# A change to a kernel

A Trainium2 kernel in raw Bass. Each change is traced through the code before it is run; then its result is given, and at the end why.

## The inputs

From the reference program:

~~~python
kernel_name = 'mk_lm_tower_d2_tok_ids256_r4_f3cadc'
~~~

The reference program's inputs, by name, type and shape:

~~~text
x: int32 [32, 512]
L0_tok_emb_table: float32 [25001, 64]
L0_tok_geo_table: float32 [25001, 64]
L0_tok_visit_table: float32 [25001, 24]
L0_tok_w_item: float32 [64, 64]
L0_tok_b_item: float32 [64]
L0_tok_w_geo: float32 [64, 64]
L0_tok_b_geo: float32 [64]
L0_tok_w_visit: float32 [24, 64]
L0_tok_b_visit: float32 [64]
L0_tok_w_fuse: float32 [192, 64]
L0_tok_b_fuse: float32 [64]
L0_tok_ln_gamma: float32 [64]
L0_tok_ln_beta: float32 [64]
L0_attn_ln1_g: float32 [64]
L0_attn_ln1_b: float32 [64]
L0_attn_mln_g: float32 [64]
L0_attn_mln_b: float32 [64]
L0_attn_w_in: float32 [64, 256]
L0_attn_conv_w: float32 [4, 128]
L0_attn_conv_b: float32 [128]
L0_attn_w_xproj: float32 [128, 100]
L0_attn_w_dt: float32 [4, 128]
L0_attn_b_dt: float32 [128]
L0_attn_A_log: float32 [128, 48]
L0_attn_D: float32 [128]
L0_attn_w_out: float32 [128, 64]
L0_attn_ln2_g: float32 [64]
L0_attn_ln2_b: float32 [64]
L0_attn_fc1_w: float32 [64, 128]
L0_attn_bn1_s: float32 [128]
L0_attn_bn1_b: float32 [128]
L0_attn_Wr: float32 [128, 128]
L0_attn_Wi: float32 [128, 128]
L0_attn_rb: float32 [128]
L0_attn_ib: float32 [128]
L0_attn_fc2_w: float32 [128, 64]
L0_attn_bn2_s: float32 [64]
L0_attn_bn2_b: float32 [64]
L0_ffn_sW1: float32 [64, 64]
L0_ffn_sb1: float32 [64]
L0_ffn_sW2: float32 [64, 128]
L0_ffn_sb2: float32 [128]
L0_ffn_sW3: float32 [128, 64]
L0_ffn_sb3: float32 [64]
L0_ffn_eW1: float32 [4, 64, 128]
L0_ffn_eb1: float32 [4, 128]
L0_ffn_eW2: float32 [4, 128, 64]
L0_ffn_eb2: float32 [4, 64]
L0_ffn_eW3: float32 [4, 64, 64]
L0_ffn_eb3: float32 [4, 64]
L0_ffn_gW: float32 [64, 4]
L0_ffn_gb: float32 [4]
L1_attn_edge_index: int32 [2, 16384]
L1_attn_edge_attr: float32 [16384, 3]
L1_attn_Wq: float32 [64, 64]
L1_attn_bq: float32 [64]
L1_attn_Wk: float32 [64, 64]
L1_attn_bk: float32 [64]
L1_attn_Wv: float32 [64, 64]
L1_attn_bv: float32 [64]
L1_attn_Wo: float32 [64, 64]
L1_attn_bo: float32 [64]
L1_attn_We: float32 [3, 8]
L1_attn_be: float32 [8]
L1_ffn_router_w: float32 [8, 64]
L1_ffn_w1: float32 [8, 64, 64]
L1_ffn_b1: float32 [8, 64]
L1_ffn_w2: float32 [8, 64, 64]
L1_ffn_b2: float32 [8, 64]
~~~

## The kernel

This version passes the check below. Parts that the changes do not touch are left out, as marked.

~~~python
from contextlib import ExitStack
import concourse.bass as bass
from concourse import mybir
F32 = mybir.dt.float32
BF16 = mybir.dt.bfloat16
I32 = mybir.dt.int32
ALU = mybir.AluOpType
ACT = mybir.ActivationFunctionType
AX = mybir.AxisListType
P = 128
SEQS, L, D = 32, 512, 64
C = L // P
G = SEQS * C
# ... lines 14 to 16 left out
DIN, DST, DTR = 128, 48, 4
CONV = 4
FD = 128
HEADS, HD = 8, 8
# ... lines 21 to 23 left out
ds = bass.ds
class Count:
    def __init__(self, base=0):
        self.base, self.n = base, 0
    def up(self):
        self.n += 1
        return 1
    @property
    def value(self):
        return self.base + self.n
def past(n):
    return n + 1
# ... lines 36 to 41 left out
def renew(nc):
    with nc.Block() as block:
        @block.sync
        def _(sp):
            numbers = sorted(nc.released_uncleared_semaphores)
            sp.sem_clear(range(numbers[0], numbers[-1] + 1))
def rows3(tile, g0, n):
    return tile[:, ds(g0, n), :]
def layer_norm(nc, name, src, dst, eps, gamma=None, beta=None):
    W = 16
    steps = G // W
    with ExitStack() as ctx:
# ... lines 54 to 61 left out
        spread = ctx.enter_context(nc.semaphore(f"{name}_spread"))
# ... lines 63 to 107 left out
def load(nc, name, pairs, gpsimd_pairs=()):
    with ExitStack() as ctx:
        landed = ctx.enter_context(nc.semaphore(f"{name}_landed"))
        block = ctx.enter_context(nc.Block())
        @block.sync
        def _(sp):
            for dst, src in pairs[::2]:
                sp.dma_start(dst, src).then_inc(landed, 16)
            sp.wait_ge(landed, 16 * len(pairs))
        @block.scalar
        def _(act):
            for dst, src in pairs[1::2]:
                act.dma_start(dst, src).then_inc(landed, 16)
# ... lines 121 to 126 left out
class Slots:
    def __init__(self, unroll, first, start, stop, last, count=SEQS):
        self.unroll, self.first, self.start, self.last, self.count = unroll, first, start, last, count
        self.turns = (stop - start) // unroll
    def run(self, eng, slot):
        for k in range(self.first, self.start):
            slot(0, k)
        with eng.Fori(0, self.turns) as i:
            for k in range(self.start, self.start + self.unroll):
                slot(i, k)
        for k in range(self.start + self.turns * self.unroll, self.last):
            slot(0, k)
    def live(self, i, k):
        return not isinstance(i, int) or 0 <= k < self.count
    def before(self, i, k):
        return max(0, min(k, self.count)) if isinstance(i, int) else i * self.unroll + k
    def through(self, i, k):
        return self.before(i, k + 1)
    def round_of(self, i, k):
        return i + k // self.unroll
def wait(eng, sem, n):
    if not isinstance(n, int) or n > 0:
        eng.wait_ge(sem, past(n))
def embed(nc, w, H):
    with ExitStack() as ctx:
# ... lines 152 to 165 left out
        at = [sb(f"at{p}", [P, C], I32) for p in range(2)]
# ... lines 167 to 192 left out
        with ExitStack() as run:
            sems = []
            def sem(name):
                sems.append(run.enter_context(nc.semaphore(name)))
                return sems[-1]
# ... lines 198 to 206 left out
            projected, gelus, fused, stored = sem("projected"), sem("gelus"), sem("fused"), sem("stored")
            landed = [sem(f"edge_landed{p}") for p in range(2)]
            fix_step, matched, shrunk = sem("edge_fix_step"), sem("edge_matched"), sem("edge_shrunk")
            arm(nc, sems)
# ... lines 211 to 214 left out
            def _(pool):
                def slot(i, k):
                    if live(i, k + 1):
# ... lines 218 to 220 left out
                        nc.gpsimd.tensor_copy(at[p][:], rows_at[:, ds(before(i, k + 1) * C, C)]).then_inc(at_ready, 1)
# ... lines 222 to 231 left out
            def _(pe):
                def slot(i, k):
                    p, q = k % 2, (k + 1) % 2
                    if live(i, k):
# ... lines 236 to 240 left out
                        nc.tensor.matmul(ps_vh[:], w_visit[:], visitT[p][:], start=True, stop=True).then_inc(projected, 1)
                    if live(i, k + 1):
                        pe.wait_ge(gathered[q], pipe.round_of(i, k + 1) * (16 * C) + 16 * C)
                        pe.sem_inc(passed, 1)
                        for c in range(C):
                            nc.tensor.transpose(ps_pair[:, c * P:(c + 1) * P], rows[q][:, c, 0:P], w["ident"][:])
                        for c in range(C):
                            last = nc.tensor.transpose(ps_visit[:, c * P:(c + 1) * P], rows[q][:, c, P:ROW],
                                                       w["ident"][:])
# ... lines 250 to 262 left out
            def _(vec):
                def search(i, k):
                    n, p = before(i, k), k % 2
                    wait(vec, landed[p], (pipe.round_of(i, k) + 1) * 16)
# ... lines 267 to 269 left out
                    vec.tensor_tensor(fixed[:], target[p][:], wrapped[:], ALU.add).then_inc(fix_step, 1)
# ... lines 271 to 276 left out
                    vec.tensor_reduce(w["last_of"][:, ds(n * C, C)], match[:], AX.X, ALU.max).then_inc(shrunk, 1)
                def slot(i, k):
                    if live(i, k + 1):
                        q = (k + 1) % 2
                        wait(vec, turned, through(i, k + 1))
                        wait(vec, projected, before(i, k))
# ... lines 283 to 290 left out
            def _(act):
                def slot(i, k):
                    p, q = k % 2, (k + 1) % 2
                    if live(i, k):
                        wait(act, projected, through(i, k))
                        wait(act, fused, before(i, k - 1))
                        nc.scalar.activation(pair_h[p][:], ps_ph[:], ACT.Gelu, bias=b_pair[:])
                        nc.scalar.activation(visit_h[p][0:D, :], ps_vh[:], ACT.Gelu, bias=b_visit[:]).then_inc(gelus, 1)
                    if live(i, k + 1):
                        wait(act, turned, through(i, k + 1))
                        nc.scalar.activation(visitT[q][:], ps_visit[:], ACT.Copy).then_inc(visit_copied, 1)
                    if live(i, k - 1):
                        wait(act, fused, through(i, k - 1))
                        act.sem_inc(passed, 1)
                        nc.scalar.activation(rows3(H, before(i, k - 1) * C, C), ps_fuse[:], ACT.Gelu).then_inc(stored, 1)
                pipe.run(act, slot)
            @block.sync
            def _(sp):
                def slot(i, k):
                    if live(i, k + 1):
# ... lines 311 to 313 left out
                        edges = ds(before(i, k + 1) * EDGE_STEP, EDGE_STEP)
# ... lines 315 to 317 left out
        layer_norm(nc, "tok_ln", H, H, 1e-5, gamma, beta)
        with ExitStack() as run:
# ... lines 320 to 322 left out
            def _(vec):
                W = 16
                with vec.Fori(0, G // W) as k:
                    vec.tensor_tensor(rows3(H, k * W, W), rows3(H, k * W, W),
                                      keep[:, ds(k * W, W)].unsqueeze(2).to_broadcast([P, W, D]),
                                      ALU.mult).then_inc(masked, 1)
                    vec.wait_ge(masked, k * 2 + 1)
                    vec.tensor_tensor(rows3(H, k * W, W), rows3(H, k * W, W), rows3(emb, k * W, W),
                                      ALU.add).then_inc(masked, 1)
def move(nc, name, dst, src):
    with ExitStack() as ctx:
        moved = ctx.enter_context(nc.semaphore(f"{name}_moved"))
        block = ctx.enter_context(nc.Block())
        @block.sync
        def _(sp):
            sp.dma_start(dst, src).then_inc(moved, 16)
            sp.wait_ge(moved, 16)
# ... lines 340 to 346 left out
def mamba_inputs(nc, w, H, X, scr):
    with ExitStack() as ctx:
# ... lines 349 to 352 left out
        w_in = sb("pre_w_in", [D, 2 * DIN])
        w_bc = sb("pre_w_bc", [DIN, 2 * DST])
        w_dtin = sb("pre_w_dtin", [DIN, DTR])
        w_dt = sb("pre_w_dt", [DTR, DIN])
        taps = sb("pre_taps", [DIN, CONV])
        conv_b = sb("pre_conv_b", [DIN, 1])
        dt_b = sb("pre_dt_b", [DIN, 1])
        load(nc, "pre_w", [
            (norms[0][:], spread_row(w["L0_attn_ln1_g"])), (norms[1][:], spread_row(w["L0_attn_ln1_b"])),
            (norms[2][:], spread_row(w["L0_attn_mln_g"])), (norms[3][:], spread_row(w["L0_attn_mln_b"])),
            (w_in[:], w["L0_attn_w_in"]), (w_bc[:], w["L0_attn_w_xproj"][:, DTR:]),
            (w_dtin[:], w["L0_attn_w_xproj"][:, 0:DTR]), (w_dt[:], w["L0_attn_w_dt"]),
            (taps[:], w["conv_taps"]), (conv_b[:], column(w["L0_attn_conv_b"])),
            (dt_b[:], column(w["L0_attn_b_dt"]))])
        layer_norm(nc, "ln_x", H, X, 1e-5)
        layer_norm(nc, "ln_1", X, T, 1e-3, norms[0], norms[1])
        layer_norm(nc, "ln_2", T, T, 1e-3, norms[2], norms[3])
        s = Stage(nc, ctx, "pre")
        cur = s.two("cur", [P, C, D])
        mT = s.one("mT", [D, L])
        conv = s.one("conv", [DIN, L])
        u, gate, delta = s.two("u", [DIN, L]), s.two("gate", [DIN, L]), s.two("delta", [DIN, L])
        parts = s.two("parts", [2 * DST, 3, L], BF16)
# ... lines 376 to 382 stand in the diff
        gated, u_ready, xdbl, dt_copied = (s.counter(n) for n in ("gated", "u_ready", "xdbl", "dt_copied"))
        dt_spread, soft_step, softened = s.counter("dt_spread"), s.counter("soft_step"), s.counter("softened")
        soft_max, delta_ready = s.counter("soft_max"), s.counter("delta_ready")
        high, rest_ready, mid, split = (s.counter(n) for n in ("high", "rest_ready", "mid", "split"))
# ... lines 387 to 393 stand in the diff
        @block.gpsimd
        def _(pool):
            def slot(i, k):
                if live(i, k + 1):
                    wait(pool, turned, before(i, k))
                    nc.gpsimd.tensor_copy(cur[(k + 1) % 2][:], rows3(T, before(i, k + 1) * C, C)).then_inc(cur_ready, 1)
            pipe.run(pool, slot)
        @block.tensor
# ... lines 402 to 432 stand in the diff
            def convolve(i, k):
                wait(vec, projected, through(i, k))
                wait(vec, u_ready, before(i, k))
                step = Count(before(i, k) * (CONV - 1))
                xm = ps_xm[k % 2]
                vec.tensor_scalar(conv[:], xm[:], taps[:, CONV - 1:CONV], None, ALU.mult).then_inc(tap_done, step.up())
                for tap in range(CONV - 2, -1, -1):
                    lag = CONV - 1 - tap
                    wait(vec, tap_done, step.value)
                    done = vec.scalar_tensor_tensor(conv[:, lag:], xm[:, 0:L - lag], taps[:, tap:tap + 1],
                                                    conv[:, lag:], ALU.mult, ALU.add)
                    if tap:
                        done.then_inc(tap_done, step.up())
# ... lines 446 to 451 stand in the diff
                    nc.vector.tensor_copy(mT[:], ps_m[:]).then_inc(m_copied, 1)
                if live(i, k):
# ... lines 454 to 505 stand in the diff
            def slot(i, k):
                if live(i, k):
                    wait(sp, gated, through(i, k))
                    sp.sem_inc(passed, 1)
                    sp.dma_start(scr["gate"][:, ds(before(i, k), 1), :], gate[k % 2][:].unsqueeze(1)).then_inc(saved[k % 2], 16)
# ... lines 511 to 524 stand in the diff
NR = 12
ROUNDS = DST // NR
PAIRS = SEQS // 2
AHEAD = 8
LOG_EPS = -27.631021115928547
def selective_scan(nc, w, X, scr):
    with ExitStack() as ctx:
        s = Stage(nc, ctx, "scan")
        GROUP = 3
        RING = 2 * GROUP
        A = s.one("A", [DIN, DST])
        skip, w_out = s.one("skip", [DIN, 1]), s.one("w_out", [DIN, D])
        sel_f = s.one("sel_f", [3 * NR, NR, P])
        sel = s.one("sel", [3 * NR, NR, P], BF16)
        ones, bias = s.one("ones", [P, L]), s.one("bias", [P, 1])
        load(nc, "scan_w", [(A[:], w["L0_attn_A_log"]), (skip[:], column(w["L0_attn_D"])),
                            (w_out[:], w["L0_attn_w_out"]), (sel_f[:], w["scan_select"])])
        pair_shape = [DIN, 2, L]
        delta, u, gate = s.two("delta", pair_shape), s.two("u", pair_shape), s.one("gate", pair_shape)
        bc = s.two("bc", [3 * NR, 2 * ROUNDS, 2, L], BF16)
        du, after = s.two("du", pair_shape), s.two("after", pair_shape)
# ... lines 546 to 550 left out
        ps_b = s.banks("ps_b", pair_shape)
        ps_c, ps_y = s.bank("ps_c", pair_shape), s.bank("ps_y", pair_shape)
        ps_o = ps_c[:, 0, :].rearrange("p (g d) -> p g d", d=D)
        passed, a_step, loaded, gate_in = (s.counter(n) for n in ("passed", "a_step", "loaded", "gate_in"))
# ... lines 555 to 557 left out
        y_taken, y_gated, projected, added = (s.counter(n) for n in ("y_taken", "y_gated", "projected", "added"))
        block = s.block()
        pipe = Slots(2, -1, 1, PAIRS - 1, PAIRS + 1, PAIRS)
        live, before, through = pipe.live, pipe.before, pipe.through
# ... lines 562 to 569 left out
        def _(sp):
            def slot(i, k):
                if live(i, k + 1):
# ... lines 573 to 576 left out
                    sp.dma_start(delta[p][:], scr["delta"][:, ds(pair * 2, 2), :]).then_inc(loaded, 16)
                    sp.dma_start(u[p][:], scr["u"][:, ds(pair * 2, 2), :]).then_inc(loaded, 16)
                    for part in range(3):
                        for half in range(2):
                            src = scr["bc"][half * DST:(half + 1) * DST, part, ds(pair * 2, 2), :]
                            sp.dma_start(bc[p][part * NR:(part + 1) * NR, half * ROUNDS:(half + 1) * ROUNDS],
                                         src.rearrange("(j r) s t -> r j (s t)", r=NR)
                                         .rearrange("r j (s t) -> r j s t", s=2)).then_inc(loaded, 16)
                if live(i, k):
                    wait(sp, y_gated, before(i, k))
                    sp.sem_inc(passed, 1)
                    sp.dma_start(gate[:], scr["gate"][:, ds(before(i, k) * 2, 2), :]).then_inc(gate_in, 16)
            pipe.run(sp, slot)
        @block.tensor
        def _(pe):
            def spread(dst, p, r, j, half):
                for s in range(2):
                    last = nc.tensor.matmul(dst[:, s, :], sel[:, r, :], bc[p][:, ds(half * ROUNDS + j, 1), s, :],
                                            start=True, stop=True)
                return last
            def output(i, k):
# ... lines 598 to 601 left out
                last.then_inc(projected, 1)
            def slot(i, k):
# ... lines 604 to 612 left out
                def y_item(r, j, first=False, final=False):
                    pe.wait_ge(weighted, done(item(i, k, j, r)))
                    for s in range(2):
                        last = nc.tensor.matmul(ps_y[:, s, :], w["ident"][:], ch[r % 2][:, s, :],
# ... lines 617 to 659 left out
        def _(act):
            def slot(i, k):
                if live(i, k):
                    act.wait_ge(loaded, past(through(i, k) * (16 * LOADS)))
                    act.wait_ge(prepared, past(through(i, k) * 3))
                    with act.Fori(0, ROUNDS) as j:
                        for r0 in range(0, NR, GROUP):
                            for r in range(r0, r0 + GROUP):
# ... lines 668 to 670 left out
                                nc.scalar.activation(decay[r % RING][:, :, 1:], delta[k % 2][:, :, 1:], ACT.Exp,
                                                     scale=A[:, ds(j * NR + r, 1)]).then_inc(decayed, 1)
                            for r in range(r0, r0 + GROUP):
# ... lines 674 to 676 left out
                                nc.scalar.activation(guard[r % RING][:], after[k % 2][:], ACT.Sigmoid,
                                                     scale=A[:, ds(j * NR + r, 1)], bias=bias[:]).then_inc(guarded, 1)
            act.sem_inc(decayed, AHEAD)
            act.sem_inc(guarded, AHEAD)
            nc.scalar.activation(A[:], A[:], ACT.Exp).then_inc(a_step, 1)
# ... lines 682 to 684 left out
        def _(pool):
# ... lines 686 to 691 left out
            def gate_output(i, k):
                wait(pool, y_taken, through(i, k))
                wait(pool, gate_in, through(i, k) * 16)
                nc.gpsimd.tensor_tensor(y[:], y[:], gate[:], ALU.mult).then_inc(y_gated, 1)
# ... lines 696 to 709 left out
        def _(vec):
            def prepare(i, k):
# ... lines 712 to 715 left out
                for s in range(2):
                    vec.tensor_tensor_scan(after[p][:, s, L - 2::-1], ones[:, 0:L - 1], delta[p][:, s, L - 1:0:-1],
                                           0.0, ALU.mult, ALU.add).then_inc(prepared, 1)
                vec.tensor_tensor(du[p][:], delta[p][:], u[p][:], ALU.mult).then_inc(prepared, 1)
            def take_y(i, k):
                vec.wait_ge(summed, done(through(i, k) * DST - 1))
                wait(vec, projected, before(i, k))
                vec.scalar_tensor_tensor(y[:], u[k % 2][:], skip[:], ps_y[:], ALU.mult, ALU.add).then_inc(y_taken, 1)
            def add_output(i, k):
                wait(vec, projected, through(i, k))
                pair = before(i, k)
                vec.tensor_tensor(rows3(X, pair * (2 * C), 2 * C), rows3(X, pair * (2 * C), 2 * C), ps_o,
                                  ALU.add).then_inc(added, 1)
            def slot(i, k):
# ... lines 730 to 732 left out
                def scan(r, j):
# ... lines 734 to 737 left out
                    vec.tensor_tensor_scan(h[r % 2][:].rearrange("p s t -> p (s t)"),
                                           decay[r % RING][:].rearrange("p s t -> p (s t)"),
                                           ps_b[r % 2][:].rearrange("p s t -> p (s t)"),
                                           0.0, ALU.mult, ALU.add).then_inc(scanned, 1)
# ... lines 742 to 802 left out
class Stage:
    def __init__(self, nc, ctx, name):
        self.nc, self.ctx, self.name, self.sems = nc, ctx, name, []
# ... lines 806 to 809 left out
    def bank(self, name, shape, dt=F32):
        return self.ctx.enter_context(self.nc.psum_tensor(f"{self.name}_{name}", shape, dt))
    def banks(self, name, shape, dt=F32):
        return [self.bank(f"{name}{p}", shape, dt) for p in range(2)]
    def counter(self, name):
        self.sems.append(self.ctx.enter_context(self.nc.semaphore(f"{self.name}_{name}")))
        return self.sems[-1]
    def counters(self, name):
        return [self.counter(f"{name}{p}") for p in range(2)]
# ... lines 819 to 821 left out
def fourier_mixer(nc, w, H):
    with ExitStack() as ctx:
# ... lines 824 to 857 left out
        cur = s.two("cur", [P, C, D])
        ps_a, ps_b = s.banks("ps_a", [P, L]), s.banks("ps_b", [P, L])
        ps_c, ps_d = s.banks("ps_c", [P, C, FD]), s.banks("ps_d", [P, L])
        passed, ready = s.counter("passed"), s.counter("ready")
# ... lines 862 to 882 left out
                        last = nc.tensor.transpose(ps_a[p][0:D, c * P:(c + 1) * P], cur[p][:, c, :], w["ident"][:])
# ... lines 884 to 961 left out
def router(nc, w, name, T, xT, route_w, experts):
    with ExitStack() as ctx:
        s = Stage(nc, ctx, f"{name}_route")
        logits = route_w["logits"]
        cur = s.two("cur", [P, C, D])
# ... lines 967 to 969 left out
        passed, ready = s.counter("passed"), s.counter("ready")
        cur_ready, turned = s.counters("cur_ready"), s.counters("turned")
        kept, copied = s.counters("kept"), s.counters("copied")
        scored, saved = s.counters("scored"), s.counters("saved")
# ... lines 974 to 989 left out
                        last = nc.tensor.transpose(ps_t[p][:, c * P:(c + 1) * P], cur[p][:, c, :], w["ident"][:])
# ... lines 991 to 1092 left out
GATE_ROWS = 2 * PART_ROW + E1
def gate_parts(nc, name, comb, parts, experts, ones):
    with ExitStack() as ctx:
        rest = ctx.enter_context(nc.sbuf_tensor(f"{name}_rest", [P, G, experts], F32))
        step = ctx.enter_context(nc.semaphore(f"{name}_step"))
# ... lines 1098 to 1113 left out
def expert_ffn(nc, w, H):
    with ExitStack() as outer:
# ... lines 1116 to 1127 left out
        with ExitStack() as ctx:
# ... lines 1129 to 1153 left out
            cur = s.two("cur", [P, C, GATE_ROWS])
# ... lines 1155 to 1170 left out
            passed, ready = s.counter("passed"), s.counter("ready")
# ... lines 1172 to 1174 left out
            spread, gated = s.counter("spread"), s.counter("gated")
# ... lines 1176 to 1190 left out
            def _(pe):
                def layer_1(i, k, n):
                    items = (n,) if n == E0 else (n, n + 1)
# ... lines 1194 to 1197 left out
                    for n in items:
                        up = slice(D, P) if n % 2 else slice(0, D)
# ... lines 1200 to 1225 left out
                        last = nc.tensor.transpose(ps_t[:, c * P:(c + 1) * P], cur[k % 2][:, c, :], w["ident"][:])
# ... lines 1227 to 1277 left out
            def _(act):
                def act_1(i, k, n):
                    wait(act, first, before(i, k) * N1 + n + 1)
                    if n == E0:
                        to, bias = s1[k % 2][:], sb1[:]
                    else:
                        to, bias = h1[n % 2][n // 2][:], eb1[:, n:n + 1]
                    m = D if n == E0 else P
                    nc.scalar.activation(to, ps_1[(k * N1 + n) % 2][0:m, :], ACT.Relu, bias=bias).then_inc(first_act, 1)
                def act_2(i, k, n):
# ... lines 1288 to 1290 left out
                    to, bias = (h2[n][k % 2], eb2[:, n:n + 1]) if n < 2 else (s2[k % 2], sb2[:])
# ... lines 1292 to 1309 left out
            def _(vec):
                def gate(i, k, q):
# ... lines 1312 to 1329 left out
def edge_bias(nc, w, bias_scr):
    with ExitStack() as ctx:
# ... lines 1332 to 1334 left out
        last, found = s.one("last", [P, C]), s.one("found", [P, C])
        at = s.one("at", [P, C], I32)
        attr = s.one("attr", [P, C, 3])
        we, be = s.one("we", [P, 3, HEADS]), s.one("be", [P, HEADS])
        value, term = s.one("value", [P, HEADS, C]), s.one("term", [P, HEADS, C])
        parts, rest = s.one("parts", [HEADS * C, 3, P], BF16), s.one("rest", [HEADS * C, P])
# ... lines 1341 to 1346 left out
        turned, high, rest_ready, mid = s.counter("turned"), s.counter("high"), s.counter("rest_ready"), s.counter("mid")
# ... lines 1348 to 1393 left out
            nc.tensor.transpose(ps_v[:], value[:].rearrange("p h c -> p (h c)"), w["ident"][:]).then_inc(turned, 1)
# ... lines 1395 to 1400 left out
PARTS = 3
# ... lines 1402 to 1406 left out
def edge_attention(nc, w, H):
# ... lines 1408 to 1417 left out
    with ExitStack() as ctx:
# ... lines 1419 to 1447 left out
        cur = s.one("cur", [P, C, D])
        parts, rest = s.one("parts", [P, PARTS, L], BF16), s.one("rest", [P, L])
# ... lines 1450 to 1459 left out
        ps_m = s.bank("ps_m", [P, L])
        passed, ready = s.counter("passed"), s.counter("ready")
# ... lines 1462 to 1478 left out
        pipe = Slots(UNROLL, -1, 4, SEQS - 2, SEQS + 4)
        live, before, through, round_of = pipe.live, pipe.before, pipe.through, pipe.round_of
# ... lines 1481 to 1553 left out
                    last = nc.tensor.transpose(ps_m[:, c * P:(c + 1) * P], o_rows[quad][:, c * P:(c + 1) * P], w["ident"][:])
# ... lines 1555 to 1572 left out
                            last = nc.tensor.transpose(ps_m[0:D, c * P:(c + 1) * P], cur[:, c, :], w["ident"][:])
# ... lines 1574 to 1583 left out
                        nc.tensor.transpose(ps_m[0:ROWS, 0:P], peaks[(k - 1) % UNROLL][:], w["ident"][:]).then_inc(pk_done, 1)
# ... lines 1585 to 1618 left out
        def _(act):
# ... lines 1620 to 1623 left out
            def slot(i, k):
                for step in range(STEPS):
# ... lines 1626 to 1637 left out
                    if live(i, k - 2):
# ... lines 1639 to 1643 left out
                        nc.scalar.activation(probs[quad][:, h, c:c + 2, :], ps_col[n % 2][:], ACT.Exp).then_inc(powered, 1)
                    if step == 5 and live(i, k + 1):
                        wait(act, qk_rest, through(i, k + 1))
                        nc.scalar.activation(parts[:, 1, :], rest[:], ACT.Copy).then_inc(qk_mid, 1)
                    if step == 7 and live(i, k - 1):
                        wait(act, pk_rest, through(i, k - 1))
                        nc.scalar.activation(peak_parts[:, 1, :], peak_rest[:], ACT.Copy).then_inc(pk_mid, 1)
            pipe.run(act, slot)
        @block.vector
        def _(vec):
            def normalise(i, k, quad):
# ... lines 1655 to 1661 left out
                vec.tensor_tensor(o_norm[:, :, quad, :].rearrange("p c (h x) -> p c h x", x=HD), o[:, :, :, 0:HD],
                                  share[:].unsqueeze(3).to_broadcast([P, C, QUAD, HD]), ALU.mult).then_inc(normed, 1)
            def slot(i, k):
                for step in range(STEPS):
# ... lines 1666 to 1672 left out
                    if step == 0 and live(i, k - 4):
                        wait(vec, out_done, through(i, k - 4))
                        g0 = before(i, k - 4) * C
                        vec.tensor_tensor(rows3(H, g0, C), rows3(H, g0, C),
                                          ps_m[:, 0:C * D].rearrange("p (c d) -> p c d", d=D), ALU.add).then_inc(added, 1)
                    if step == 2 and live(i, k + 1):
                        wait(vec, turned, through(i, k + 1))
                        wait(vec, v_done, before(i, k + 1))
                        nc.vector.tensor_copy(xT[0:D, :], ps_m[0:D, :]).then_inc(x_copied, 1)
                    if step == 4 and live(i, k + 1):
                        wait(vec, qk_high, through(i, k + 1))
                        wait(vec, qk_low, before(i, k + 1))
                        vec.tensor_tensor(rest[:], ps_m[:], parts[:, 0, :], ALU.subtract).then_inc(qk_rest, 1)
                    if step == 6 and live(i, k + 1):
                        wait(vec, qk_mid, through(i, k + 1))
                        vec.tensor_tensor(parts[:, 2, :], rest[:], parts[:, 1, :], ALU.subtract).then_inc(qk_low, 1)
# ... lines 1689 to 1707 left out
                    if step == 14 and live(i, k - 3):
                        wait(vec, n_turned, through(i, k - 3))
                        wait(vec, out_done, before(i, k - 3))
                        nc.vector.tensor_copy(oT[0:D, :], ps_m[0:D, :]).then_inc(n_copied, 1)
            vec.tensor_scalar(wqk[:, 0:D], wqk[:, 0:D], HD ** -0.5, None, ALU.mult).then_inc(ready, 1)
            pipe.run(vec, slot)
def gelu_experts(nc, w, H):
    pairs = E1 // 2
    with ExitStack() as outer:
# ... lines 1717 to 1730 left out
        with ExitStack() as ctx:
# ... lines 1732 to 1746 left out
            cur = s.two("cur", [P, C, GATE_ROWS])
            gT = s.two("gT", [GATE_ROWS, L])
            gb = s.two("gb", [GATE_ROWS, L], BF16)
            gb_ready, ready = s.counter("gb_ready"), s.counter("ready")
            h = [s.two(f"h{q}", [P, L]) for q in range(pairs)]
            hg = [s.two(f"hg{q}", [P, L]) for q in range(pairs)]
            ps_t = s.bank("ps_t", [GATE_ROWS, L])
            ps_1, ps_g = s.banks("ps_1", [P, L]), s.banks("ps_g", [P, L])
            ps_e = s.bank("ps_e", [P, L])
            ps_o = s.bank("ps_o", [P, C, D])
# ... lines 1757 to 1763 left out
            spread, gated = s.counter("spread"), s.counter("gated")
            out_done, added = s.counter("out_done"), s.counter("added")
            block = s.block()
            pipe = Slots(2, -1, 2, SEQS - 1, SEQS + 1)
            live, before, through = pipe.live, pipe.before, pipe.through
            @block.gpsimd
            def _(pool):
                def slot(i, k):
                    if live(i, k + 1):
                        wait(pool, first, before(i, k) * pairs)
                        nc.gpsimd.tensor_copy(x[(k + 1) % 2][:], xT[:, ds(before(i, k + 1) * L, L)]).then_inc(x_ready, 1)
                        wait(pool, turned, before(i, k))
                        nc.gpsimd.tensor_copy(cur[(k + 1) % 2][:], gates[:, ds(before(i, k + 1) * C, C), :]).then_inc(cur_ready, 1)
                pipe.run(pool, slot)
            @block.tensor
            def _(pe):
                def first_layers(i, k, q):
# ... lines 1781 to 1784 left out
                    for u in range(2):
                        up = slice(u * D, (u + 1) * D)
                        nc.tensor.matmul(ps_1[u][:], w1[up, q // 2, :], x[k % 2][up, :],
                                         start=True, stop=True).then_inc(first, 1)
                def spread_gates(i, k, q):
                    wait(pe, gated, before(i, k) * pairs + q - 1)
# ... lines 1791 to 1794 left out
                def turn_gates(i, k, tiles):
# ... lines 1796 to 1799 left out
                    for c in tiles:
                        last = nc.tensor.transpose(ps_t[:, c * P:(c + 1) * P], cur[k % 2][:, c, :], w["ident"][:])
                    if C - 1 in tiles:
                        last.then_inc(turned, 1)
                def output_halves(i, k):
                    wait(pe, gated, through(i, k) * pairs)
# ... lines 1806 to 1843 left out
                pe.wait_ge(ready, past(1))
                pipe.run(pe, slot)
            @block.scalar
            def _(act):
                def slot(i, k):
                    for q in range(pairs):
                        if live(i, k):
                            wait(act, first, before(i, k) * pairs + q + 1)
                            if q == 0:
                                wait(act, gated, before(i, k - 1) * pairs)
                            nc.scalar.activation(h[q][k % 2][:], ps_1[q % 2][:], ACT.Gelu, bias=b1[:, q:q + 1]).then_inc(gelus, 1)
                        if q == 1 and live(i, k - 1):
                            wait(act, halved, through(i, k - 1))
                            wait(act, out_done, before(i, k - 1))
                            nc.scalar.activation(halves[:], ps_e[:], ACT.Copy).then_inc(halves_ready, 1)
                    if live(i, k + 1):
                        wait(act, gT_ready, through(i, k + 1))
                        wait(act, spread, before(i, k) * pairs)
                        nc.scalar.activation(gb[(k + 1) % 2][:], gT[(k + 1) % 2][:], ACT.Copy).then_inc(gb_ready, 1)
                pipe.run(act, slot)
            @block.vector
            def _(vec):
                def slot(i, k):
                    if live(i, k):
                        for q in range(pairs):
                            wait(vec, spread, before(i, k) * pairs + q + 1)
                            wait(vec, gelus, before(i, k) * pairs + q + 1)
                            if q == 0:
                                wait(vec, halved, before(i, k - 1))
                            vec.tensor_tensor(hg[q][k % 2][:], h[q][k % 2][:], ps_g[q % 2][:], ALU.mult).then_inc(gated, 1)
                    if live(i, k + 1):
                        wait(vec, turned, through(i, k + 1))
                        wait(vec, halved, before(i, k))
                        nc.vector.tensor_copy(gT[(k + 1) % 2][:], ps_t[:]).then_inc(gT_ready, 1)
                    if live(i, k - 1):
                        wait(vec, out_done, through(i, k - 1))
                        g0 = before(i, k - 1) * C
# ... lines 1881 to 1887 stand in the diff
        ident = ctx.enter_context(nc.sbuf_tensor("ident", [P, P], F32))
# ... lines 1889 to 1910 stand in the diff
            @block.sync
            def _(sp):
                sp.dma_start(out.rearrange("b (c p) d -> p (b c) d", p=P), H[:]).then_inc(written, 16)
                sp.wait_ge(written, 16)
def layouts(inputs):
    import numpy as np
    a = {}
    for name, x in inputs.items():
        a[name] = np.ascontiguousarray(np.asarray(x))
    ids = a.pop("x")
    a["ids"] = np.ascontiguousarray(ids.reshape(G, P).T)
    a["table"] = np.concatenate([a.pop("L0_tok_emb_table"), a.pop("L0_tok_geo_table"), a.pop("L0_tok_visit_table")], axis=1)
    a["conv_taps"] = np.ascontiguousarray(a.pop("L0_attn_conv_w").T)
    a["scan_select"] = np.tile(np.repeat(np.eye(NR, dtype=np.float32)[:, :, None], P, axis=2), (3, 1, 1))
    a["eb1_columns"] = np.ascontiguousarray(a.pop("L0_ffn_eb1").T)
    a["eb2_columns"] = np.ascontiguousarray(a.pop("L0_ffn_eb2").reshape(E0 // 2, P).T)
    a["router_columns"] = np.ascontiguousarray(a.pop("L1_ffn_router_w").T)
# ... lines 1928 to 1933 left out
    a["edge_bases"] = (EDGE_STEP * np.arange(SEQS, dtype=np.float32)).reshape(1, SEQS)
# ... lines 1935 to 1952 left out
def kernel(**inputs):
# ... lines 1954 to 1957 left out
    w = {n: nc.dram_tensor(f"in_{n}", a.shape, mybir.dt.from_np(a.dtype), kind="ExternalInput").ap() for n, a in arrays.items()}
    out = nc.dram_tensor("out", (SEQS, L, D), F32, kind="ExternalOutput").ap()
    program(nc, w, out)
    r = _run(nc, [{f"in_{n}": a for n, a in arrays.items()}], core_ids=[0])
    return r.results[0]["out"]
~~~

## The check

Each version is built for the chip and then run in the instruction-level simulator with its race detector on. The run must end, and the outputs must be finite and agree with the reference within bounds. A version can fail by a data race, a semaphore race, a deadlock, NaN or inf, wrong values, a read of memory that it has not written, or a refusal by the build. The simulator fills memory that was never written with NaN and refuses most reads of bytes that still belong to an earlier tile. The race detector takes semaphore waits and drains, with what follows from them, as order. Queue order serves between TensorE's matmuls and transposes, except in the row-tile case below; on another engine it does not order a compute instruction's write after an earlier compute instruction's read, whatever the distance. It also counts as data races, when nothing orders them, two engines on one PSUM bank and 32-partition quadrant, reads included; two matmuls from different row tiles of one tiling mode into one bank and quadrant; and two Pool instructions in which different Q7 cores both read or both write the same 16 partitions, the cores being counted from each operand's start partition. A wait on an engine's compute instruction covers its earlier compute instructions. Most reads of SBUF or PSUM bytes last written under another tensor's name are refused, padding included.

## Change 1, to the kernel above

~~~diff
--- before.py
+++ after.py
@@ -376,7 +376,7 @@
         rest, dts = s.one("rest", [2 * DST, L]), s.one("dts", [DTR, L])
         size, soft = s.one("size", [DIN, L]), s.one("soft", [DIN, L])
         ps_m = s.bank("ps_m", [D, L])
-        ps_xm, ps_res = s.banks("ps_xm", [DIN, L]), s.bank("ps_res", [DIN, L])
+        ps_xm, ps_res = s.banks("ps_xm", [DIN, L]), s.banks("ps_res", [DIN, L])
         ps_bc, ps_dt, ps_delta = s.bank("ps_bc", [2 * DST, L]), s.bank("ps_dt", [DTR, L]), s.bank("ps_delta", [DIN, L])
         passed, cur_ready, turned, m_copied = (s.counter(n) for n in ("passed", "cur_ready", "turned", "m_copied"))
         projected, tap_done, convolved = s.counter("projected"), s.counter("tap_done"), s.counter("convolved")
@@ -387,7 +387,7 @@
         saved = s.counters("saved")
         block = s.block()
         SAVES = 4
-        pipe = Slots(2, -1, 2, SEQS - 1, SEQS + 1)
+        pipe = Slots(2, -1, 3, SEQS - 1, SEQS + 2)
         live, before, through = pipe.live, pipe.before, pipe.through
         def is_saved(eng, i, k):
             wait(eng, saved[k % 2], pipe.round_of(i, k) * (16 * SAVES))
@@ -402,31 +402,33 @@
         def _(pe):
             def slot(i, k):
                 if live(i, k + 1):
+                    q = (k + 1) % 2
                     wait(pe, cur_ready, through(i, k + 1))
                     wait(pe, m_copied, before(i, k + 1))
                     pe.sem_inc(passed, 1)
                     for c in range(C):
-                        last = nc.tensor.transpose(ps_m[:, c * P:(c + 1) * P], cur[(k + 1) % 2][:, c, :], w["ident"][:])
+                        last = nc.tensor.transpose(ps_m[:, c * P:(c + 1) * P], cur[q][:, c, :], w["ident"][:])
                     last.then_inc(turned, 1)
                 if live(i, k - 1):
-                    wait(pe, dt_copied, through(i, k - 1))
-                    wait(pe, delta_ready, before(i, k - 1))
+                    wait(pe, u_ready, through(i, k - 1))
+                    wait(pe, dt_copied, before(i, k - 1))
+                    wait(pe, rest_ready, before(i, k - 1))
                     pe.sem_inc(passed, 1)
-                    nc.tensor.matmul(ps_delta[:], w_dt[:], dts[:], start=True, stop=True).then_inc(dt_spread, 1)
+                    nc.tensor.matmul(ps_dt[:], w_dtin[:], u[(k - 1) % 2][:], start=True, stop=True)
+                    nc.tensor.matmul(ps_bc[:], w_bc[:], u[(k - 1) % 2][:], start=True, stop=True).then_inc(xdbl, 1)
                 if live(i, k + 1):
                     wait(pe, m_copied, through(i, k + 1))
                     wait(pe, convolved, before(i, k))
-                    wait(pe, gated, before(i, k + 1))
+                    wait(pe, gated, before(i, k))
                     pe.sem_inc(passed, 1)
-                    nc.tensor.matmul(ps_xm[(k + 1) % 2][:], w_in[:, 0:DIN], mT[:], start=True, stop=True)
-                    nc.tensor.matmul(ps_res[:], w_in[:, DIN:], mT[:], start=True, stop=True).then_inc(projected, 1)
-                if live(i, k):
-                    wait(pe, u_ready, through(i, k))
-                    wait(pe, dt_copied, before(i, k))
-                    wait(pe, rest_ready, before(i, k))
+                    nc.tensor.matmul(ps_xm[q][:], w_in[:, 0:DIN], mT[:], start=True, stop=True)
+                    nc.tensor.matmul(ps_res[q][:], w_in[:, DIN:], mT[:], start=True, stop=True).then_inc(projected, 1)
+                if live(i, k - 1):
+                    wait(pe, dt_copied, through(i, k - 1))
+                    wait(pe, soft_step, before(i, k - 1) * 2)
+                    wait(pe, soft_max, before(i, k - 1))
                     pe.sem_inc(passed, 1)
-                    nc.tensor.matmul(ps_dt[:], w_dtin[:], u[k % 2][:], start=True, stop=True)
-                    nc.tensor.matmul(ps_bc[:], w_bc[:], u[k % 2][:], start=True, stop=True).then_inc(xdbl, 1)
+                    nc.tensor.matmul(ps_delta[:], w_dt[:], dts[:], start=True, stop=True).then_inc(dt_spread, 1)
             pipe.run(pe, slot)
         @block.vector
         def _(vec):
@@ -446,6 +448,11 @@
                     else:
                         done.then_inc(convolved, 1)
             def slot(i, k):
+                if live(i, k - 2):
+                    wait(vec, dt_spread, through(i, k - 2))
+                    wait(vec, delta_ready, before(i, k - 2))
+                    wait(vec, soft_step, before(i, k - 2) * 2 + 1)
+                    vec.tensor_scalar(size[:], ps_delta[:], dt_b[:], 0.0, ALU.add, ALU.max).then_inc(soft_max, 1)
                 if live(i, k + 1):
                     wait(vec, turned, through(i, k + 1))
                     wait(vec, projected, before(i, k + 1))
@@ -454,52 +461,47 @@
                     convolve(i, k)
                 if live(i, k - 1):
                     p = (k - 1) % 2
+                    wait(vec, xdbl, through(i, k - 1))
+                    wait(vec, dt_spread, before(i, k - 1))
+                    nc.vector.tensor_copy(dts[:], ps_dt[:]).then_inc(dt_copied, 1)
+                if live(i, k - 2):
+                    wait(vec, softened, through(i, k - 2))
+                    wait(vec, soft_max, through(i, k - 2))
+                    is_saved(vec, i, k - 2)
+                    vec.tensor_tensor(delta[k % 2][:], size[:], soft[:], ALU.add).then_inc(delta_ready, 1)
+                if live(i, k - 1):
                     wait(vec, high, through(i, k - 1))
                     wait(vec, split, before(i, k - 1))
                     vec.tensor_tensor(rest[:], ps_bc[:], parts[p][:, 0, :], ALU.subtract).then_inc(rest_ready, 1)
-                    wait(vec, softened, before(i, k - 1))
-                    wait(vec, dt_spread, through(i, k - 1))
-                    wait(vec, delta_ready, before(i, k - 1))
-                    wait(vec, soft_step, before(i, k - 1) * 2 + 1)
-                    vec.tensor_scalar(size[:], ps_delta[:], dt_b[:], 0.0, ALU.add, ALU.max).then_inc(soft_max, 1)
                     wait(vec, mid, through(i, k - 1))
                     vec.tensor_tensor(parts[p][:, 2, :], rest[:], parts[p][:, 1, :], ALU.subtract).then_inc(split, 1)
-                if live(i, k):
-                    wait(vec, xdbl, through(i, k))
-                    wait(vec, dt_spread, before(i, k))
-                    nc.vector.tensor_copy(dts[:], ps_dt[:]).then_inc(dt_copied, 1)
-                if live(i, k - 1):
-                    wait(vec, softened, through(i, k - 1))
-                    wait(vec, soft_max, through(i, k - 1))
-                    is_saved(vec, i, k - 1)
-                    vec.tensor_tensor(delta[p][:], size[:], soft[:], ALU.add).then_inc(delta_ready, 1)
             pipe.run(vec, slot)
         @block.scalar
         def _(act):
             def slot(i, k):
+                if live(i, k - 2):
+                    wait(act, dt_spread, through(i, k - 2))
+                    wait(act, delta_ready, before(i, k - 2))
+                    step = Count(before(i, k - 2) * 2)
+                    nc.scalar.activation(soft[:], ps_delta[:], ACT.Abs, bias=dt_b[:]).then_inc(soft_step, step.up())
+                    wait(act, soft_step, step.value)
+                    nc.scalar.activation(soft[:], soft[:], ACT.Exp, scale=-1.0).then_inc(soft_step, step.up())
+                    wait(act, soft_step, step.value)
+                    nc.scalar.activation(soft[:], soft[:], ACT.Ln, bias=1.0).then_inc(softened, 1)
+                if live(i, k):
+                    wait(act, projected, through(i, k))
+                    is_saved(act, i, k)
+                    nc.scalar.activation(gate[k % 2][:], ps_res[k % 2][:], ACT.Silu).then_inc(gated, 1)
+                    wait(act, convolved, through(i, k))
+                    wait(act, xdbl, before(i, k - 1))
+                    nc.scalar.activation(u[k % 2][:], conv[:], ACT.Silu, bias=conv_b[:]).then_inc(u_ready, 1)
                 if live(i, k - 1):
                     q = (k - 1) % 2
                     wait(act, xdbl, through(i, k - 1))
                     is_saved(act, i, k - 1)
                     nc.scalar.activation(parts[q][:, 0, :], ps_bc[:], ACT.Copy).then_inc(high, 1)
-                if live(i, k):
-                    wait(act, projected, through(i, k))
-                    is_saved(act, i, k)
-                    nc.scalar.activation(gate[k % 2][:], ps_res[:], ACT.Silu).then_inc(gated, 1)
-                    wait(act, convolved, through(i, k))
-                    wait(act, xdbl, before(i, k - 1))
-                    nc.scalar.activation(u[k % 2][:], conv[:], ACT.Silu, bias=conv_b[:]).then_inc(u_ready, 1)
-                if live(i, k - 1):
                     wait(act, rest_ready, through(i, k - 1))
                     nc.scalar.activation(parts[q][:, 1, :], rest[:], ACT.Copy).then_inc(mid, 1)
-                    wait(act, dt_spread, through(i, k - 1))
-                    wait(act, delta_ready, before(i, k - 1))
-                    step = Count(before(i, k - 1) * 2)
-                    nc.scalar.activation(soft[:], ps_delta[:], ACT.Abs, bias=dt_b[:]).then_inc(soft_step, step.up())
-                    wait(act, soft_step, step.value)
-                    nc.scalar.activation(soft[:], soft[:], ACT.Exp, scale=-1.0).then_inc(soft_step, step.up())
-                    wait(act, soft_step, step.value)
-                    nc.scalar.activation(soft[:], soft[:], ACT.Ln, bias=1.0).then_inc(softened, 1)
             pipe.run(act, slot)
         @block.sync
         def _(sp):
@@ -511,14 +513,15 @@
                     wait(sp, u_ready, through(i, k))
                     sp.sem_inc(passed, 1)
                     sp.dma_start(scr["u"][:, ds(before(i, k), 1), :], u[k % 2][:].unsqueeze(1)).then_inc(saved[k % 2], 16)
+                if live(i, k - 2):
+                    wait(sp, delta_ready, through(i, k - 2))
+                    sp.sem_inc(passed, 1)
+                    sp.dma_start(scr["delta"][:, ds(before(i, k - 2), 1), :], delta[k % 2][:].unsqueeze(1)).then_inc(saved[k % 2], 16)
                 if live(i, k - 1):
                     p = (k - 1) % 2
                     wait(sp, split, through(i, k - 1))
                     sp.sem_inc(passed, 1)
                     sp.dma_start(scr["bc"][:, :, ds(before(i, k - 1), 1), :], parts[p][:].unsqueeze(2)).then_inc(saved[p], 16)
-                    wait(sp, delta_ready, through(i, k - 1))
-                    sp.sem_inc(passed, 1)
-                    sp.dma_start(scr["delta"][:, ds(before(i, k - 1), 1), :], delta[p][:].unsqueeze(1)).then_inc(saved[p], 16)
             pipe.run(sp, slot)
             for p in range(2):
                 sp.wait_ge(saved[p], past(16 * SAVES * (SEQS // 2)))
@@ -1881,7 +1884,7 @@
                         vec.tensor_tensor(rows3(H, g0, C), rows3(H, g0, C), ps_o[:], ALU.add).then_inc(added, 1)
                 nc.vector.tensor_copy(pick_b[:], pick[:]).then_inc(ready, 1)
                 pipe.run(vec, slot)
-def program(nc, w, out):
+def program(nc, w, out, upto=99, since=0):
     with ExitStack() as ctx:
         w["gathered"] = [ctx.enter_context(nc.semaphore(f"gathered{n}")) for n in range(3)]
         w["last_of"] = ctx.enter_context(nc.sbuf_tensor("last_of", [P, SEQS * C], F32))
@@ -1889,22 +1892,30 @@
         load(nc, "consts", [(ident[:], w["identity"])])
         w["ident"] = ident
         H = ctx.enter_context(nc.sbuf_tensor("H", [P, G, D], F32))
-        embed(nc, w, H)
+        if since:
+            load(nc, 'since', [(H[:], w['H_in'])])
+        else:
+            embed(nc, w, H)
         scr = {n: nc.dram_tensor(f"scratch_{n}", shape, dt).ap() for n, shape, dt in (
             ("H", (P, G, D), F32), ("gate", (DIN, SEQS, L), F32), ("u", (DIN, SEQS, L), F32),
             ("delta", (DIN, SEQS, L), F32), ("bc", (2 * DST, 3, SEQS, L), BF16))}
-        move(nc, "spill", scr["H"], H[:])
-        mamba_inputs(nc, w, H, H, scr)
-        selective_scan(nc, w, H, scr)
+        if upto >= 1 and since < 1:
+            move(nc, "spill", scr["H"], H[:])
+            mamba_inputs(nc, w, H, H, scr)
+            selective_scan(nc, w, H, scr)
         w["scr_H"] = scr["H"]
-        renew(nc)
-        fourier_mixer(nc, w, H)
-        renew(nc)
-        expert_ffn(nc, w, H)
-        renew(nc)
-        edge_attention(nc, w, H)
-        renew(nc)
-        gelu_experts(nc, w, H)
+        if upto >= 2 and since < 2:
+            renew(nc)
+            fourier_mixer(nc, w, H)
+        if upto >= 3 and since < 3:
+            renew(nc)
+            expert_ffn(nc, w, H)
+        if upto >= 4 and since < 4:
+            renew(nc)
+            edge_attention(nc, w, H)
+        if upto >= 5:
+            renew(nc)
+            gelu_experts(nc, w, H)
         with ExitStack() as run:
             written = run.enter_context(nc.semaphore("written"))
             block = run.enter_context(nc.Block())
~~~

### Trace

1. Hunks in order.
- PSUM: `ps_res` goes from one bank to two, `ps_res[0]` and `ps_res[1]`.
- Pipeline: `Slots(2, -1, 3, SEQS - 1, SEQS + 2)` replaces start 2 and last SEQS + 1.
- PE: the x-projection (`ps_dt`, `ps_bc`) moves to item k-1 before the `w_in` matmuls. The `ps_delta` matmul moves after them, still on item k-1. The `gated` wait loosens from `before(i, k + 1)` to `before(i, k)`.
- Vector: `soft_max` and the `delta` add move to item k-2, and the `dts` copy moves to item k-1.
- Scalar: Abs/Exp/Ln moves to the slot's head on item k-2. The gate and `u` activations come next, then the parts of item k-1.
- SP: the save of `delta` moves to item k-2, between the `u` save and the `bc` save.
- `program`: gains `upto` and `since`, defaulting to 99 and 0.

2. PSUM space. `ps_m` takes 1 bank, `ps_xm` 2, `ps_res` 2, and `ps_bc`, `ps_dt`, `ps_delta` 1 each, which makes 8. Each is 512 fp32 = 2048 bytes per partition, one bank. The Trainium skill's PSUM page gives 8 banks per partition, so the sum fits exactly. `ident` and `H`, which live outside, are SBUF.

3. Slot arithmetic. Turns = (31 - 3) // 2 = 14. The prologue runs k = -1, 0, 1, 2. The loop runs k = 3 and 4 with i = 0..13, covering items 3..30. The epilogue runs 31, 32, 33. The last `live(i, k - 2)` is k = 33, item 31. In the loop the smallest item is k-2 = 1 and the largest is k+1 = 31, so always-true `live` is right there. `round_of(i, 3)` is i + 1 and the item is 2i + 3, whose half is i + 1. Parity and round agree.

4. Is `ps_res[q]` overwritten too soon? The matmul of item k+1 waits `gated` at `before(i, k)`, so items up to k-1 have been read. Item k-1 is the last user of that bank. `ps_xm[q]` has `convolved` at `before(i, k)`, the same distance. Both close on those waits.

5. Are `ps_dt` and `ps_bc` safe? For item k-1 PE waits `dt_copied` at `before(i, k - 1)` and `rest_ready` at `before(i, k - 1)`. The subtract behind `rest_ready` itself waited `high`, so the scalar read of `ps_bc` is covered too. `u[(k - 1) % 2]` is ready by `u_ready`, and its overwrite waits `xdbl` at `before(i, k - 1)`, item k-2. Ordered.

6. `ps_delta` has two readers. Scalar's Abs reads it. Vector's max waits `soft_step` at `before(i, k - 2) * 2 + 1`, so the Abs of that same item is finished before the read begins. PE's next write waits `soft_step` at `before * 2` and `soft_max` at `before`, so both reads of the previous item are over. `size` and `soft` are rewritten only after `delta_ready` of the previous item. No bank collision here.

7. `dts` is rewritten after `dt_spread` at `before(i, k - 1)`. `rest` is rewritten after `split`, which follows `mid`, the scalar read of it. `mT` is rewritten after `projected` at `before(i, k + 1)`. All closed.

8. Now the saves. `is_saved` waits `saved[k % 2]` for `round_of * (16 * SAVES)`, that is 64 per earlier item of the same parity. One item's four saves are gate, u, bc and delta. When does SP issue each now? For item j: gate and u in slot j, bc in slot j+1, delta in slot j+2. Slot j+2 is also the slot of gate(j+2), which has the same parity. Does the order inside that slot matter?

9. SP by hand, from the printed lines:
- Slot 0: gate(0), u(0) on `saved[0]`: 32.
- Slot 1: gate(1), u(1) on `saved[1]`; bc(0) on `saved[0]`: 48.
- Slot 2: first `wait(sp, gated, through(i, k))`, that is three gates done, then gate(2), then `u_ready` and u(2). Only after these come `wait(sp, delta_ready, through(i, k - 2))` and delta(0).

So before SP passes the `gated` wait of slot 2, `saved[0]` can hold at most 48 counts over its armed base.

10. Scalar in slot 2: it runs Abs/Exp/Ln for item 0. Then come `wait(act, projected, through(i, k))` and `is_saved(act, i, k)` with k = 2. The round is 2 // 2 = 1, so the wait is for 64 counts (65 with `past`) on `saved[0]`. The third `gated` increment sits on the activation after that wait. It needs delta(0) saved; delta(0) sits behind SP's wait for the third `gated`. That is a cycle.

11. Can anything else feed `saved[0]`? Only SP's four DMAs increment it, each by 16. Item 1's use `saved[1]`. Could the base hide 16 counts? `past(n)` adds 1 only, and the closing `past(16 * SAVES * (SEQS // 2))` uses the same base. Since n = 64 is a positive int, `wait` does not skip it. SP executes its waits in program order, so the delta DMA cannot be issued past a blocked wait.

12. The old order did not have this: delta(k-1) went out in slot k, so item 0's four saves were issued in slot 1, before slot 2's gate wait.

13. Does the machine reach this point? Slots -1..1 need only `is_saved` with round 0, where n = 0 skips. Vector slot 2 waits `softened` for item 0, which scalar gives before it stalls, and `is_saved` for item 0 skips, so `delta_ready` rises. Vector itself then stalls at `high` for item 1, issued by scalar after its gate. The stall is at item 2 on every schedule.

14. The `program` edit: with `upto=99, since=0` every stage runs, `w['H_in']` is never touched, and the call `program(nc, w, out)` still fits.

15. Forecast: steps 4 to 7 leave no race before the stall. The cycle of steps 9 and 10, scalar on `saved[0]` and SP on `gated`, is certain in the last prologue slot of `mamba_inputs`. The run should stop there as a deadlock.

Verdict before the run: it deadlocks (chance of passing: 2 in 100).

### Result

The version deadlocked.

~~~text
DeadlockException: Deadlock detected!
simulate(): machine quiescent with 6 timeline(s) still parked — deadlock:
  Core 0: ACT waits for SP, SP waits for ACT.
  The program has branches, so an instruction said to be still to come may never run.
  Core 0: ACT is stuck at I-1942 (Activation, kernel.py:494): pre_saved0 (Sem169) is 49 and must be >= 65. SP I-2087 (DMACopy, kernel.py:512) would add 16, but comes 1 instruction after I-2086, where SP is stuck; 8 more instructions would add to it.
  Core 0: SP is stuck at I-2086 (EventSemaphore, just before kernel.py:512): pre_gated (Sem156) is 3 and must be >= 4. ACT I-1942 (Activation, kernel.py:494) would add 1, but ACT is stuck at it; 3 more instructions would add to it.
  Core 0: PE is stuck at I-1622 (RegisterAlu, just before kernel.py:417): pre_u_ready (Sem157) is 3 and must be >= 4. ACT I-1945 (Activation, kernel.py:497) would add 1, but comes 2 instructions after I-1942, where ACT is stuck; 3 more instructions would add to it.
  Core 0: PL is stuck at I-17241 (FusedRegOps, just before kernel.py:399): pre_turned (Sem151) is 6 and must be >= 7. PE I-1617 (Matmult, kernel.py:410) adds 1 on each pass of its loop, and PE is stuck in that loop at I-1622; 1 more instruction would add to it.
  Core 0: DVE is stuck at I-1754 (EventSemaphore, just before kernel.py:475): pre_high (Sem165) is 2 and must be >= 3. ACT I-1947 (Activation, kernel.py:502) would add 1, but comes 3 instructions after I-1942, where ACT is stuck; 4 more instructions would add to it.
~~~

## Trying a fix

Steps 9 and 10 found it: ACT needs `pre_saved0` at 65 and sees 49, because delta(0)'s 16 are queued behind SP's `pre_gated` wait, 3 of 4. The repair must issue delta(k-2) before gate(k); moving that block to the head of SP's slot does so.

~~~diff
--- before.py
+++ after.py
@@ -507,4 +507,8 @@
         def _(sp):
             def slot(i, k):
+                if live(i, k - 2):
+                    wait(sp, delta_ready, through(i, k - 2))
+                    sp.sem_inc(passed, 1)
+                    sp.dma_start(scr["delta"][:, ds(before(i, k - 2), 1), :], delta[k % 2][:].unsqueeze(1)).then_inc(saved[k % 2], 16)
                 if live(i, k):
                     wait(sp, gated, through(i, k))
@@ -514,8 +518,4 @@
                     sp.sem_inc(passed, 1)
                     sp.dma_start(scr["u"][:, ds(before(i, k), 1), :], u[k % 2][:].unsqueeze(1)).then_inc(saved[k % 2], 16)
-                if live(i, k - 2):
-                    wait(sp, delta_ready, through(i, k - 2))
-                    sp.sem_inc(passed, 1)
-                    sp.dma_start(scr["delta"][:, ds(before(i, k - 2), 1), :], delta[k % 2][:].unsqueeze(1)).then_inc(saved[k % 2], 16)
                 if live(i, k - 1):
                     p = (k - 1) % 2
~~~

Vector's delta(k-2) needs the x-projection of k-1 and ACT's `softened` of k-2, both ahead of gate(k), so SP's new first wait closes no cycle. `saved` then reaches 64 per earlier item before ACT's gate, and later increments follow that wait. The counts per item and the eight PSUM banks stay as they were. The remaining risk is a race in the reordered stage that the deadlock hid; the `gated` order now follows through delta's save. Chance of passing: 88 in 100.

The patched version passed the check.

The run confirms the diagnosis and the reordering: `mamba_inputs` no longer stalls and the whole check passes, though the patched version was not run on a chip. The patch cures the cycle and keeps the deeper pipeline and both `ps_res` banks. ACT's gate(k) still waits for delta(k-2) to land, as it did before change 1, and SP now issues that transfer before gate(k)'s. The statement that the repair must issue delta(k-2) before gate(k) holds only while `is_saved` counts all four transfers on one counter; a separate counter for each transfer, not tried here, would also break this cycle, since `gate[k % 2]` is read only by its own save. No other printed place needs mending.

## Why change 1 failed

The rule comes from the code: before ACT overwrites `gate[k % 2]`, `is_saved(act, i, k)` asks for all four transfers of every earlier item of that parity. So SP has to issue item k-2's four before it waits for gate(k). Before the change, bc(k-1) and delta(k-1) both went out in slot k, one slot ahead of that need. A chip would hang too: the Trainium skill's page on debugging hangs lists unsatisfiable semaphore waits as a cause.

The trace in hindsight. The first forecast was right, and steps 9 and 10 decided it. Step 13's vector stall at `high` for item 1 is confirmed by 2 against 3.

Step 12 is false in "item 0's four saves were issued in slot 1": in the kernel before the change gate(0) and u(0) went out in slot 0, and only bc(0) and delta(0) in slot 1. All four were still issued before slot 2, which is what protected the same `is_saved` there.

The deadlock did not settle steps 4 to 7 on PSUM and SBUF reuse. The patched version keeps those lines and passed with the race detector on, which supports them.

To carry over. When a change moves one of several transfers that share a completion counter to a later pipeline slot, recount what the counter holds at each wait, and check that the moved transfer is not queued behind a wait which the blocked engine must satisfy.
